# A change to a kernel

A Trainium2 kernel in raw Bass. Each change is traced through the code before it is run; then its result is given, and at the end why.

## The inputs

From the reference program:

~~~python
kernel_name = 'mk_hybrid_d1_jaxref_r4_156df9'
~~~

The reference program's inputs, by name, type and shape:

~~~text
L0_attn_a_x: float32 [2, 2048, 256]
L0_attn_a_Wq: float32 [16, 256, 16]
L0_attn_a_Wk: float32 [16, 256, 16]
L0_attn_a_Wv: float32 [16, 256, 16]
L0_attn_b_in_proj_w: float32 [8, 1024, 256]
L0_attn_b_conv_w: float32 [8, 512, 1, 4]
L0_attn_b_conv_b: float32 [8, 512]
L0_attn_b_out_proj_w: float32 [8, 256, 512]
L0_attn_b_router_w1: float32 [128, 256]
L0_attn_b_router_w2: float32 [8, 128]
L0_ffn_weight: float32 [256, 256]
~~~

## The kernel

This version passes the check below. Parts that the changes do not touch are left out, as marked.

~~~python
from contextlib import ExitStack
import numpy as np
import concourse.bass as bass
from concourse import mybir
# ... lines 5 to 10 stand in the diff
P = 128
BATCH, SEQ, EMB = 2, 2048, 256
TOK = BATCH * SEQ
TILES = TOK // P
SBLK = TOK // 512
KC = EMB // P
HEADS, DH = 16, 16
GRP = 4
NGRP = HEADS // GRP
QBLK = SEQ // 512
KTILES = SEQ // P
EXPERTS, INNER, TAPS, RH = 8, 512, 4, 128
# ... lines 23 to 25 left out
NEG = -1e30
# ... lines 27 to 31 left out
PICKS = 2
NBLK = (PICKS * TOK - EXPERTS) // P + EXPERTS
BLK_COLS = NBLK + NBLK % 2
PAD = TAPS - 1
PIECE = 512
X_JOBS, JOBS = TAPS * KC, TAPS * KC + KC + KC
W_COLS = JOBS * 2 * PIECE
W_PIECES = 4
W_DMAS = W_PIECES + 1
class Chain:
    def __init__(self, eng, sem, base=0):
        self.eng, self.sem, self.base, self.n = eng, sem, base, 0
    def __call__(self, ins):
        ins.then_inc(self.sem, 1)
        self.n += 1
        self.eng.wait_ge(self.sem, self.base + self.n)
XN_SLOTS = 3
class NormBuffers:
    def __init__(self, env, keep):
        sem = env["sem"]
# ... lines 52 to 60 left out
        self.counted = sem("norm_counted")
# ... lines 62 to 67 left out
class Norm:
    def __init__(self, env, name, base):
        sem = env["sem"]
        self.env, self.res, self.b, self.base = env, env["res"], env["norm"], base
        self.high_done_s, self.low_done_s = sem(name + "_n_high"), sem(name + "_n_low")
    def place(self, sb, ps, banks, used=None, per=1, ps_t=None):
        self.used, self.per, self.banks = used, per, banks
        self.xt_hi = sb("xt_hi", [P, 2, KC, 512], F32R)
        self.xt_lo = sb("xt_lo", [P, 2, KC, 512], F32R)
        self.ps_t = ps("ps_t", [P, banks, KC, 512]) if ps_t is None else ps_t
    def moments(self, dve, i):
        n, first = self.base + i, i % SBLK * 4
        if n >= SBLK:
            dve.wait_ge(self.b.root_done, n - SBLK + 1)
        for t in range(4):
            ins = dve.bn_stats(self.b.stats[:, first + t], self.res[:, first + t, :])
        ins.then_inc(self.b.counted, 1)
    def root_of(self, pool, i, blocks):
        s, n, first = self.b, self.base + i, i % SBLK * 4
        last, tiles = n + blocks - 1, slice(first, first + 4 * blocks)
        link = Chain(pool, s.root_chain, s.links)
# ... lines 89 to 91 left out
        pool.wait_ge(s.counted, last + 1)
# ... lines 93 to 154 left out
def load_piece(sp, env, e, job, win_t, wout_t, taps_t):
    par = job % 2
    raw, taps, loaded = env["raw"][:, par], env["raw_taps"][:, par], env["piece_loaded"][par]
# ... lines 158 to 170 left out
def pieces_loaded(e, job):
    n, per = job // 2, 2 * X_JOBS // 2 + (JOBS - X_JOBS) // 2
# ... lines 173 to 176 left out
def expand_piece(pool, env, e, job):
    par = job % 2
    n = e * JOBS + job
    ones = env["ones"][:, 0:1].to_broadcast([P, PIECE])
# ... lines 181 to 190 left out
def phase_project(nc, env, consts, x, wq_t, wk_t, wv_t, wf_t, qk_parts):
    with ExitStack() as ctx:
        def sb(name, shape, dt=F32):
            return ctx.enter_context(nc.sbuf_tensor("pj_" + name, shape, dt))
        def ps(name, shape):
            return ctx.enter_context(nc.psum_tensor("pj_" + name, shape, F32))
        def sem(name):
            return env["sem"]("pj_" + name)
# ... lines 199 to 213 left out
        norm = Norm(env, "pj", 0)
# ... lines 215 to 377 left out
    out, pending, wait = [], None, 0
# ... lines 379 to 403 left out
    at = made = 0
# ... lines 405 to 411 left out
        mine = []
# ... lines 413 to 417 left out
        before = 2 if mine else 3
# ... lines 419 to 429 left out
            order.append(("add",) + tiles[x - 2][:2])
        if final and x in NORM_AHEAD:
# ... lines 432 to 434 left out
def phase_attention(nc, env, qk_parts, max_rows, following, win_t, wout_t, taps_t):
    with ExitStack() as ctx:
        def sb(name, shape, dt=F32):
            return ctx.enter_context(nc.sbuf_tensor("at_" + name, shape, dt))
        sem = env["sem"]
        ident, identb, mask_q, mask_k = env["ident"], env["identb"], env["mask_q"], env["mask_k"]
# ... lines 441 to 456 left out
        ps_s = ctx.enter_context(nc.psum_tensor("at_ps_s", [P, S_BANKS, 512], F32))
# ... lines 458 to 472 left out
        negated, nm_ready, lift_chain, placed = sem("at_negated"), sem("at_nm_ready"), sem("at_lift_chain"), sem("at_placed")
# ... lines 474 to 481 left out
        with nc.Block() as block:
# ... lines 483 to 645 left out
            def _(act):
                def turn(g, order):
                    s = n = k = 0
                    turn_slot = 0
                    for step in order:
                        kind, b, q = step[:3]
# ... lines 652 to 674 left out
            def _(dve):
# ... lines 676 to 689 left out
                def place(b, q, made):
                    dve.wait_ge(slot_read, made)
                    dve.tensor_copy(qb[b][QK_ROWS:S_ROWS, :, q * 512:(q + 1) * 512],
                                    lift_row[QK_ROWS:S_ROWS, :].unsqueeze(1).to_broadcast([MAX_ROWS, GRP, 512]))\
                       .then_inc(placed, 1)
                dve.sem_inc(placed, 1)
                k = n = through = 0
                for step in prologue:
                    kind, b, q = step[:3]
# ... lines 699 to 702 left out
                    elif kind == "lift":
                        fetch(k % 2, n, k)
                        n += 1
                        through = k + 1
# ... lines 707 to 709 left out
                def turn(g, order):
                    k = n_lift = n_turn = through = 0
                    for step in order:
                        kind, b, q = step[:3]
                        made = g * n_slot + n_pro + k
# ... lines 715 to 724 left out
                        elif kind == "lift":
                            fetch(k % 2, g * n_block + pro_lifts + n_lift, made)
                            n_lift += 1
                            through = k + 1
                        elif kind == "place":
                            place(b, q, g * n_slot + n_pro + through)
                        elif kind == "turn":
                            dve.wait_ge(slot_made, made + 1)
# ... lines 733 to 738 left out
                            through = k + 1
                            n_turn += 1
                        elif kind == "add":
                            dve.wait_ge(slot_read, g * n_slot + n_pro + through)
                            r = res[:, tile0:tile0 + 4, bass.ts(g, GRP * DH)]
                            dve.tensor_tensor(r, r, gain[:].rearrange("p t h d -> p t (h d)"), ALU.add).then_inc(added, 1)
# ... lines 745 to 748 left out
def load_expert(sp, env, e, conv_b):
    par = e % 2
    buf, loaded = env["w_buf"], env["w_loaded"][par]
    n = W_COLS // W_PIECES
    for k in range(W_PIECES):
# ... lines 754 to 762 stand in the diff
        def ps(n, shape):
            return ctx.enter_context(nc.psum_tensor("rt_" + n, shape, F32))
        def sem(n):
            return env["sem"]("rt_" + n)
        ident, ones, res = env["ident"], env["ones"], env["res"]
        w_tern, scale = env["w_tern"], env["scale"]
        w1_raw = sb("w1_raw", [P, KC, RH])
# ... lines 770 to 802 stand in the diff
        rows_g, rows_w, rows_s = env["rows_g"], env["rows_w"], env["rows_s"]
        need, side, upto, final = env["need"], env["side"], env["upto"], env["final"]
        last_i = sb("last_i", [P, SBLK], mybir.dt.int32)
        loaded, w1_hi_done, w1_lo_done = sem("loaded"), sem("w1_hi"), sem("w1_lo")
        made, added, silu_done, logit = sem("made"), sem("added"), sem("silu"), sem("logit")
        norm.place(sb, ps, 2, made)
# ... lines 809 to 822 stand in the diff
            @block.sync
            def _(sp):
# ... lines 825 to 830 stand in the diff
                for b in range(BATCH):
                    sp.dma_start(xn_d[b * (PAD + SEQ):b * (PAD + SEQ) + PAD, :], zrow[0:PAD, :]).then_inc(res_stored, 16)
                sp.dma_start(res_d[TOK:TOK + P, :], zrow[:]).then_inc(res_stored, 16)
                rv = res_d[0:TOK, :].rearrange("(n p) d -> p n d", p=P)
                for i in range(SBLK):
                    n = norm.base + SBLK + i
                    sp.wait_ge(norm.b.normed, n + 1)
                    b, first = divmod(i * 512, SEQ)
                    row = b * (PAD + SEQ) + PAD + first
                    dst = xn_d[row:row + 512, :].rearrange("(t p) d -> p t d", p=P)
# ... lines 841 to 853 stand in the diff
                pool.memset(zrow[:], 0.0).then_inc(zeroed, 1)
# ... lines 855 to 882 stand in the diff
                    act.wait_ge(made, SBLK + i + 1)
                    if i > 1:
                        act.wait_ge(logit, i - 1)
# ... lines 886 to 892 stand in the diff
                        norm.apply(act, n + 3, True)
                    if n + 1 < 2 * SBLK:
                        norm.high(act, n + 1)
                    if n >= SBLK:
# ... lines 897 to 904 stand in the diff
                norm.moments(dve, SBLK - 1)
                norm.low(dve, 0)
                for n in range(2 * SBLK):
                    if n + 1 < 2 * SBLK:
                        norm.low(dve, n + 1)
                    if n < SBLK:
                        dve.wait_ge(made, n + 1)
                        r = res[:, 4 * n:4 * n + 4, :]
                        dve.scalar_tensor_tensor(out=r, in0=ps_f[:], scalar=scale[:, 0:1], in1=r,
                                                 op0=ALU.mult, op1=ALU.add).then_inc(added, 1)
                        dve.wait_ge(added, n + 1)
                        norm.moments(dve, SBLK + n)
                    if n == 0:
                        dve.wait_ge(w1_hi_done, 1)
                        dve.tensor_tensor(w1_lo[:], w1_raw[:], w1_hi[:].bitcast(F32), ALU.subtract).then_inc(w1_lo_done, 1)
                    if SBLK <= n + 3 < 2 * SBLK:
                        before = n + 3 - SBLK
                        if before >= XN_SLOTS:
# ... lines 923 to 1019 stand in the diff
                norm.turn(pe, 1)
                for n in range(2 * SBLK):
                    i = n - SBLK
                    norm.wait_parts(pe, n)
                    hi, lo = norm.xt_hi[:, n % 2], norm.xt_lo[:, n % 2]
# ... lines 1025 to 1032 left out
                    else:
# ... lines 1034 to 1038 left out
                        for c in range(KC):
                            for a, b in ((w1_hi, hi), (w1_hi, lo), (w1_lo, hi)):
                                ins = pe.matmul(ps_r[:], a[:, c], b[:, c], start=(k == 0), stop=(k == 3 * KC - 1))
                                k += 1
                    ins.then_inc(made, 1)
                    if n + 2 < 2 * SBLK:
                        norm.turn(pe, n + 2)
                    if i >= 0:
                        pe.wait_ge(silu_done, i + 1)
# ... lines 1048 to 1065 stand in the diff
                pe.sem_inc(summed, 1)
def phase_mixture(nc, env, norm, conv_b, out):
    with ExitStack() as ctx:
        def sb(n, shape, dt=F32):
            return ctx.enter_context(nc.sbuf_tensor("mx_" + n, shape, dt))
        def ps(n, shape):
            return ctx.enter_context(nc.psum_tensor("mx_" + n, shape, F32))
        def sem(n):
            return env["sem"]("mx_" + n)
# ... lines 1075 to 1083 stand in the diff
        x_in = sb("x_in", [P, INNER])
        x_act, z_act = sb("x_act", [P, 2, INNER]), sb("z_act", [P, 2, INNER])
        a_hi = sb("a_hi", [P, CCH, P], F32R)
        a_lo = sb("a_lo", [P, CCH, P], F32R)
        y = [sb(f"y{j}", [P, EMB]) for j in range(2)]
        ps_xz, ps_ho = ps("ps_xz", [P, 2, 2, INNER]), ps("ps_ho", [P, 4, 512])
        ps_x, ps_z = ps_xz[:, 0], ps_xz[:, 1]
        ps_h = ps_ho[:, 0:2].rearrange("p a (n t) -> p (a n) t", t=P)
        ps_a = ps_ho[:, 2].rearrange("p (n t) -> p n t", t=P)
        ps_y = ps_ho[:, 3].rearrange("p (a n) -> p a n", a=2)
        res, w_tern, scale = env["res"], env["w_tern"], env["scale"]
        ps_f = ps_ho[:].rearrange("p (k a) (b n) -> p k (a b) n", k=2, b=2)
# ... lines 1096 to 1102 stand in the diff
        gated, a_turned, a_high, a_low = sem("gated"), sem("a_turned"), sem("a_high"), sem("a_low")
        y_out, y_added = sem("y_out"), sem("y_added")
        with nc.Block() as block:
            @block.sync
            def _(sp):
                sp.sem_inc(done, 1)
                for e in range(EXPERTS):
                    if e > 1:
                        sp.wait_ge(done, sp.value_load(upto[0:1, e - 2:e - 1], min_val=1, max_val=NBLK + 1))
# ... lines 1112 to 1115 left out
                for i in range(SBLK):
                    sp.wait_ge(y_added, sp.value_load(final[0:1, i:i + 1], min_val=16, max_val=NBLK * 16))
                    sp.dma_start(res[:, 4 * i:4 * i + 4, :], rv[:, 4 * i:4 * i + 4, :]).then_inc(loaded[i], 16)
# ... lines 1119 to 1123 left out
            @block.gpsimd
            def _(pool):
# ... lines 1126 to 1135 stand in the diff
                                            bass.IndirectOffsetOnAxis(rows_w[:, b:b + 1], 0)).then_inc(w_got[b % 4], 16)
                def spread(b):
                    pool.wait_ge(y_out, b + 1)
                    if b:
# ... lines 1140 to 1145 stand in the diff
                    if b + NG < NBLK:
                        fetch(b + NG)
# ... lines 1148 to 1155 left out
            def _(pe):
                def turn(b):
                    pe.wait_ge(fetched[b % NG], (b // NG + 1) * TAPS * 16)
# ... lines 1159 to 1190 left out
                def project_out(b, base):
# ... lines 1192 to 1194 left out
                    for c in range(CCH):
                        at = base + (X_JOBS + KC + c // 2) * 2 * PIECE + (c % 2) * EMB
# ... lines 1197 to 1203 left out
                base = None
                for b in range(NBLK + 1):
                    before, live = base, b < NBLK
                    if live:
                        ready = pe.value_load(need[0:1, b:b + 1], min_val=1, max_val=EXPERTS)
                        base = pe.value_load(side[0:1, b:b + 1], min_val=0, max_val=1) * W_COLS
# ... lines 1210 to 1284 left out
            def _(dve):
# ... lines 1286 to 1291 left out
                for b in range(NBLK + 1):
                    if b:
                        base = dve.value_load(side[0:1, b - 1:b], min_val=0, max_val=1)
# ... lines 1295 to 1298 left out
                        dve.tensor_tensor(x_in[:], ps_x[:, (b - 1) % 2], bias, ALU.add).then_inc(biased, 1)
# ... lines 1300 to 1303 left out
                    if b:
# ... lines 1305 to 1307 left out
                        dve.tensor_tensor(a_lo[:], ps_a, a_hi[:].bitcast(F32), ALU.subtract).then_inc(a_low, 1)
                    if b + 1 < NBLK:
                        low(b + 1)
                for i in range(SBLK):
                    dve.wait_ge(loaded[i], 16)
                    norm.moments(dve, i)
                norm.low(dve, 0)
                for i in range(SBLK):
                    if i + 1 < SBLK:
                        norm.low(dve, i + 1)
                    dve.wait_ge(made, i + 1)
                    r = res[:, 4 * i:4 * i + 4, :]
# ... lines 1320 to 1326 stand in the diff
            return ctx.enter_context(nc.sbuf_tensor("sb_" + name, shape, dt))
        env = {"sem": lambda name: ctx.enter_context(nc.semaphore(name))}
# ... lines 1329 to 1335 stand in the diff
            env[name] = keep(name, [P, n], dt)
        env["res"] = keep("res", [P, TILES, EMB])
        env["const_loaded"], env["const_dmas"] = env["sem"]("const_loaded"), len(consts)
        env["w_tern"], env["scale"] = keep("w_tern", [P, KC, EMB], F32R), keep("scale", [P, 1])
        env["norm"] = NormBuffers(env, keep)
        norm_mid, norm_last = Norm(env, "mid", SBLK), Norm(env, "last", 3 * SBLK)
        with ExitStack() as attention:
            def for_attention(name, shape, dt=F32):
                return attention.enter_context(nc.sbuf_tensor(name, shape, dt))
# ... lines 1345 to 1347 left out
            env["qk_loaded"] = [env["sem"](f"qk_loaded{b}") for b in range(BATCH)]
# ... lines 1349 to 1354 left out
                env[name] = [env["sem"](f"{name}{j}") for j in range(2)]
            for name in ("piece_made", "piece_done"):
                env[name] = env["sem"](name)
            phase_attention(nc, env, qk_parts, max_rows, norm_mid, win_t, wout_t, taps_t)
        with ExitStack() as mixture:
            def for_mixture(name, shape, dt=F32):
# ... lines 1361 to 1373 stand in the diff
    import ml_dtypes
    import concourse.bacc as bacc
    from concourse.bass_utils import run_bass_kernel_spmd
    def heads_out(w):
        return np.ascontiguousarray(np.asarray(w).transpose(1, 0, 2).reshape(EMB, HEADS * DH))
    def t(w):
# ... lines 1380 to 1385 stand in the diff
    arrays = {
        "x": np.asarray(L0_attn_a_x), "wq_t": heads_out(L0_attn_a_Wq), "wk_t": heads_out(L0_attn_a_Wk),
        "wv_t": heads_out(L0_attn_a_Wv), "win_t": t(L0_attn_b_in_proj_w),
        "taps_t": t(np.asarray(L0_attn_b_conv_w).reshape(EXPERTS, INNER, TAPS)), "conv_b": np.asarray(L0_attn_b_conv_b),
        "wout_t": t(L0_attn_b_out_proj_w), "w1_t": t(L0_attn_b_router_w1), "w2_t": t(L0_attn_b_router_w2),
# ... lines 1391 to 1397 stand in the diff
    out = nc.dram_tensor("out", (BATCH, SEQ, EMB), F32, kind="ExternalOutput").ap()
    transformer(nc, **args, out=out)
    return run_bass_kernel_spmd(nc, [arrays], core_ids=[0]).results[0]["out"]
~~~

## The check

Each version is built for the chip and then run in the instruction-level simulator with its race detector on. The run must end, and the outputs must be finite and agree with the reference within bounds. A version can fail by a data race, a semaphore race, a deadlock, NaN or inf, wrong values, a read of memory that it has not written, or a refusal by the build. The simulator fills memory that was never written with NaN and refuses most reads of bytes that still belong to an earlier tile.

## Change 1, to the kernel above

~~~diff
--- before.py
+++ after.py
@@ -5,6 +5,7 @@
 F32 = mybir.dt.float32
 F32R = mybir.dt.float32r
 BF16 = mybir.dt.bfloat16
+F16 = mybir.dt.float16
 ALU = mybir.AluOpType
 ACT = mybir.ActivationFunctionType
 AX = mybir.AxisListType
@@ -754,9 +755,16 @@
         sp.dma_start(buf[:, par, k * n:(k + 1) * n].bitcast(F32), env["wexp"][e, :, k * n:(k + 1) * n])\
           .then_inc(loaded, 16)
     sp.dma_start(env["b_buf"][:, par], conv_b[e:e + 1].to_broadcast([P, INNER])).then_inc(loaded, 16)
+def fetch_rows(pool, env, b):
+    got, rows_g = env["got"], env["rows_g"]
+    for i in range(TAPS):
+        pool.indirect_dma_start(got[:, b % 2, i * EMB:(i + 1) * EMB], None, env["xn_d"],
+                                bass.IndirectOffsetOnAxis(rows_g[:, b:b + 1], 0),
+                                element_offset=i * EMB).then_inc(env["fetched"][b % 2], 16)
 ROWS = PICKS * TILES
-CHUNK = 8
-def phase_middle(nc, env, norm, w1_t, w2_t, upper, conv_b):
+CHUNK = 16
+TOTALS = EXPERTS + SBLK
+def phase_middle(nc, env, norm, w1_t, w2_t, upper, prefix, conv_b):
     with ExitStack() as ctx:
         def sb(n, shape, dt=F32):
             return ctx.enter_context(nc.sbuf_tensor("rt_" + n, shape, dt))
@@ -770,33 +778,35 @@
         w1_hi = sb("w1_hi", [P, KC, RH], F32R)
         w1_lo = sb("w1_lo", [P, KC, RH], F32R)
         w2 = sb("w2", [P, EXPERTS])
-        above = sb("above", [P, P])
+        above, ones_b = sb("above", [P, P], BF16), sb("ones_b", [P, P], BF16)
+        tiles_before = sb("tiles_before", [P, 2, TILES * EXPERTS + TOTALS], BF16)
+        counts = sb("counts", [P, 2, P], BF16)
         zrow = sb("zrow", [P, EMB])
         rh = sb("rh", [P, 2, 512])
         lg = sb("lg", [P, TILES, EXPERTS])
         ex = sb("ex", [P, TILES, EXPERTS])
         idx = sb("idx", [P, TILES, EXPERTS])
         cand = sb("cand", [P, TILES, EXPERTS])
-        pick = sb("pick", [P, PICKS, TILES, EXPERTS])
+        pick = sb("pick", [P, PICKS, TILES, EXPERTS], BF16)
         both = sb("both", [P, TILES, EXPERTS])
         wide2 = rh[:, 0].rearrange("p (k t e) -> p k t e", k=PICKS, e=EXPERTS)
-        m1, m2 = sb("m1", [P, TILES]), sb("m2", [P, TILES])
-        w_tok = sb("w_tok", [P, ROWS])
-        w_row = sb("w_row", [ROWS, P])
-        HALF = TILES // 2
-        cum = sb("cum", [P, 2, HALF + TILES, EXPERTS])
-        few = sb("few", [P, 2, EXPERTS])
+        m0, m1, m2 = sb("m0", [P, TILES]), sb("m1", [P, TILES]), sb("m2", [P, TILES])
+        few = sb("few", [P, 3, EXPERTS])
         few_i = sb("few_i", [P, 2, EXPERTS], mybir.dt.int32)
-        incl = sb("incl", [P, 2, 4 + EXPERTS])
+        later, fewer = sb("later", [P, EXPERTS, EXPERTS]), sb("fewer", [P, EXPERTS, EXPERTS])
+        blocks, base, incl = few[:, 0], few[:, 1], few[:, 2]
         pos = sb("pos", [P, TILES, EXPERTS])
         at = sb("at", [P, ROWS])
-        at_i = sb("at_i", [P, 3, ROWS], mybir.dt.int32)
-        slot, blk = sb("slot", [P, ROWS]), sb("blk", [P, ROWS])
-        cols, rows = sb("cols", [P, P]), sb("rows", [P, ROWS])
+        spent = cand[:].bitcast(mybir.dt.int32).rearrange("p t e -> p (t e)")
+        at_i = spent[:, 0:2 * ROWS].rearrange("p (k n) -> p k n", k=2)
+        tok_i = spent[:, 0:2 * BLK_COLS].rearrange("p (k n) -> p k n", k=2)
+        slot, blk, token = sb("slot", [P, ROWS], F16), sb("blk", [P, ROWS], F16), sb("token", [P, ROWS], F16)
+        cols = sb("cols", [P, P, CHUNK], F16)
+        numbers = sb("numbers", [P, BLK_COLS])
         spare = sb("spare", [P, 1])
-        on_slot = sb("on_slot", [P, 2, CHUNK, P], F32R)
-        on_blk = sb("on_blk", [P, 2, CHUNK, BLK_COLS], F32R)
-        listed = sb("listed", [P, 5, BLK_COLS])
+        on_slot = env["got"][:].bitcast(F16).rearrange("p a (n r) -> p a n r", r=CHUNK)
+        on_blk = sb("on_blk", [P, 2, BLK_COLS, CHUNK], F16)
+        listed = sb("listed", [P, 6, BLK_COLS])
         owner = sb("owner", [P, BLK_COLS, EXPERTS])
         own = sb("own", [P, BLK_COLS])
         own_i = sb("own_i", [P, BLK_COLS], mybir.dt.int32)
@@ -809,14 +819,14 @@
         ps_f = ps("ps_f", [P, 4, EMB])
         ps_r = ps("ps_r", [P, 512])
         ps_l = ps("ps_l", [P, TILES, EXPERTS])
-        ps_k = norm.ps_t[:, 0, 0].rearrange("p (k t e) -> p k t e", k=2, e=EXPERTS)
-        ps_w = ps_f[:, 0:2].rearrange("p a n -> p (a n)")
+        ps_c = norm.ps_t[:, 0, 0, 0:2 * P].rearrange("p (h n) -> p h n", h=2)
+        ps_k, ps_n = norm.ps_t[:, 0, 1, 0:TILES * EXPERTS], norm.ps_t[:, 1, 0, 0:TOTALS]
         ps_s = ps_f[:, 2:4].rearrange("p a n -> p (a n)")
         shifted, exp_done = sem("shifted"), sem("exp")
         chain, idx_done, zeroed = sem("chain"), sem("idx"), sem("zeroed")
         xn_stored, res_stored, w_stored = [sem(f"xn_stored{j}") for j in range(XN_SLOTS)], env["res_stored"], env["w_stored"]
-        picked, ranked, w_made, w_turned, w_kept = sem("picked"), sem("ranked"), sem("w_made"), sem("w_turned"), sem("w_kept")
-        placed, slots_made, blks_made, summed = sem("placed"), sem("slots_made"), sem("blks_made"), sem("summed")
+        picked, counted, counts_kept, ranked = sem("picked"), sem("counted"), sem("counts_kept"), sem("ranked")
+        w_kept, chunks_made, summed, rows_listed = sem("w_kept"), sem("chunks_made"), sem("summed"), sem("rows_listed")
         chunks_used = sem("chunks_used")
         xn = env["norm"].xn
         with nc.Block() as block:
@@ -825,6 +835,7 @@
                 sp.dma_start(w1_raw[:], w1_t.rearrange("(c p) n -> p c n", p=P)).then_inc(loaded, 16)
                 sp.dma_start(w2[:], w2_t).then_inc(loaded, 16)
                 sp.dma_start(above[:], upper).then_inc(loaded, 16)
+                sp.dma_start(tiles_before[:], prefix.rearrange("h p n -> p h n")).then_inc(loaded, 16)
                 load_expert(sp, env, 0, conv_b)
                 xn_d, res_d = env["xn_d"], env["res_d"]
                 sp.wait_ge(zeroed, 1)
@@ -841,13 +852,9 @@
                     sp.dma_start(dst, xn[:, n % XN_SLOTS]).then_inc(xn_stored[n % XN_SLOTS], 16)
                     sp.dma_start(rv[:, 4 * i:4 * i + 4, :], res[:, 4 * i:4 * i + 4, :]).then_inc(res_stored, 16)
                 sp.wait_ge(w_kept, 1)
-                sp.dma_start(env["w_d"], w_row[:]).then_inc(w_stored, 16)
+                sp.dma_start(env["w_d"], ex[:].rearrange("p t e -> p (t e)")).then_inc(w_stored, 16)
                 load_expert(sp, env, 1, conv_b)
-                for j in range(XN_SLOTS):
-                    first = norm.base + SBLK
-                    sp.wait_ge(xn_stored[j], sum(n % XN_SLOTS == j for n in range(first, first + SBLK)) * 16)
                 sp.wait_ge(res_stored, (BATCH + 1 + SBLK) * 16)
-                sp.wait_ge(w_stored, 16)
             @block.gpsimd
             def _(pool):
                 norm.root_of(pool, SBLK - 1, 1)
@@ -855,28 +862,29 @@
                 norm.root_of(pool, SBLK, 2)
                 pool.iota(idx[:], pattern=[[0, TILES], [1, EXPERTS]], base=0, channel_multiplier=0,
                           allow_small_or_imprecise_dtypes=True).then_inc(idx_done, 1)
-                pool.iota(cols[:], pattern=[[1, P]], base=0, channel_multiplier=0,
+                pool.iota(cols[:], pattern=[[1, P], [0, CHUNK]], base=0, channel_multiplier=0,
+                          allow_small_or_imprecise_dtypes=True).then_inc(idx_done, 1)
+                pool.iota(numbers[:], pattern=[[1, BLK_COLS]], base=0, channel_multiplier=0,
+                          allow_small_or_imprecise_dtypes=True).then_inc(idx_done, 1)
+                pool.iota(later[:], pattern=[[1, EXPERTS], [-1, EXPERTS]], base=0, channel_multiplier=0,
                           allow_small_or_imprecise_dtypes=True).then_inc(idx_done, 1)
                 for k in range(PICKS):
-                    sign = 1 - 2 * k
-                    pool.iota(rows[:, k * TILES:(k + 1) * TILES], pattern=[[sign * P, TILES]], base=sign,
-                              channel_multiplier=sign, allow_small_or_imprecise_dtypes=True).then_inc(idx_done, 1)
+                    for b in range(BATCH):
+                        sign, first = 1 - 2 * b, k * TILES + b * KTILES
+                        pool.iota(token[:, first:first + KTILES], pattern=[[sign * P, KTILES]], base=sign,
+                                  channel_multiplier=sign, allow_small_or_imprecise_dtypes=True).then_inc(idx_done, 1)
                 pool.iota(spare[:], pattern=[[0, 1]], base=TOK, channel_multiplier=1,
                           allow_small_or_imprecise_dtypes=True).then_inc(idx_done, 1)
-                pool.memset(cum[:, :, 0:HALF, :], 0.0).then_inc(idx_done, 1)
-                pool.memset(incl[:, :, 0:4], 0.0).then_inc(idx_done, 1)
+                pool.memset(ones_b[:], 1.0).then_inc(idx_done, 1)
                 for i in range(SBLK + 2, 2 * SBLK, 2):
                     norm.root_of(pool, i, 2)
-                pool.wait_ge(placed, 1)
-                pool.wait_ge(idx_done, 7)
-                for c in range(ROWS // CHUNK):
-                    if c > 1:
-                        pool.wait_ge(chunks_used, c - 1)
-                    for k in range(1, CHUNK, 2):
-                        r = c * CHUNK + k
-                        ins = pool.tensor_scalar(on_blk[:, c % 2, k], cols[:, 0:BLK_COLS], blk[:, r:r + 1], rows[:, r:r + 1],
-                                                 ALU.is_equal, ALU.mult)
-                    ins.then_inc(blks_made, 1)
+                for j in range(XN_SLOTS):
+                    first = norm.base + SBLK
+                    pool.wait_ge(xn_stored[j], sum(n % XN_SLOTS == j for n in range(first, first + SBLK)) * 16)
+                pool.wait_ge(res_stored, (BATCH + 1 + SBLK) * 16)
+                pool.wait_ge(rows_listed, 1)
+                for b in range(2):
+                    fetch_rows(pool, env, b)
             @block.scalar
             def _(act):
                 def silu(i):
@@ -886,7 +894,7 @@
                     act.activation(rh[:, i % 2], ps_r[:], ACT.Silu).then_inc(silu_done, 1)
                 norm.apply(act, 2, True)
                 norm.high(act, 0)
-                act.wait_ge(loaded, 48)
+                act.wait_ge(loaded, 64)
                 act.activation(w1_hi[:], w1_raw[:], ACT.Copy).then_inc(w1_hi_done, 1)
                 for n in range(2 * SBLK):
                     if n + 3 < SBLK:
@@ -897,8 +905,6 @@
                         silu(n - SBLK)
                 act.wait_ge(shifted, 1)
                 act.activation(ex[:], cand[:], ACT.Exp).then_inc(exp_done, 1)
-                act.wait_ge(w_turned, 1)
-                act.activation(w_row[:], ps_w[0:ROWS, 0:P], ACT.Copy).then_inc(w_kept, 1)
             @block.vector
             def _(dve):
                 link = Chain(dve, chain)
@@ -923,97 +929,90 @@
                             dve.wait_ge(xn_stored[(norm.base + n + 3) % XN_SLOTS], before // XN_SLOTS * 16)
                         norm.apply(dve, n + 3)
                 dve.wait_ge(logit, SBLK)
-                dve.wait_ge(idx_done, 7)
+                dve.wait_ge(idx_done, 10)
                 def wide(a):
                     return a[:].unsqueeze(2).to_broadcast([P, TILES, EXPERTS])
-                def choose(out, top):
-                    link(dve.tensor_reduce(top[:], lg[:], AX.X, ALU.max))
-                    link(dve.tensor_tensor(out, lg[:], wide(top), ALU.not_equal))
-                    link(dve.scalar_tensor_tensor(out=out, in0=out, scalar=float(EXPERTS), in1=idx[:],
+                def choose(k, logits, top):
+                    link(dve.tensor_reduce(top[:], logits, AX.X, ALU.max))
+                    link(dve.tensor_tensor(cand[:], logits, wide(top), ALU.not_equal))
+                    link(dve.scalar_tensor_tensor(out=cand[:], in0=cand[:], scalar=float(EXPERTS), in1=idx[:],
                                                   op0=ALU.mult, op1=ALU.add))
-                    link(dve.tensor_reduce(m2[:], out, AX.X, ALU.min))
-                    link(dve.tensor_tensor(out, out, wide(m2), ALU.is_equal))
-                link(dve.tensor_copy(lg[:], ps_l[:]))
-                link(dve.tensor_reduce(m1[:], lg[:], AX.X, ALU.max))
-                dve.tensor_tensor(cand[:], lg[:], wide(m1), ALU.subtract).then_inc(shifted, 1)
-                dve.wait_ge(shifted, 1)
-                choose(pick[:, 0], m1)
-                link(dve.scalar_tensor_tensor(out=lg[:], in0=pick[:, 0], scalar=NEG, in1=lg[:],
+                    link(dve.tensor_reduce(m2[:], cand[:], AX.X, ALU.min))
+                    dve.tensor_tensor(pick[:, k], cand[:], wide(m2), ALU.is_equal).then_inc(picked, 1)
+                    dve.wait_ge(picked, k + 1)
+                choose(0, ps_l[:], m0)
+                link(dve.scalar_tensor_tensor(out=lg[:], in0=pick[:, 0], scalar=NEG, in1=ps_l[:],
                                               op0=ALU.mult, op1=ALU.add))
-                choose(pick[:, 1], m1)
-                dve.tensor_tensor(both[:], pick[:, 0], pick[:, 1], ALU.add).then_inc(picked, 1)
-                dve.wait_ge(picked, 1)
+                choose(1, lg[:], m1)
+                dve.tensor_tensor(cand[:], ps_l[:], wide(m0), ALU.subtract).then_inc(shifted, 1)
+                dve.wait_ge(counted, 1)
+                dve.tensor_copy(counts[:], ps_c).then_inc(counts_kept, 1)
+                link(dve.tensor_tensor(both[:], pick[:, 0], pick[:, 1], ALU.add))
                 dve.wait_ge(exp_done, 1)
                 link(dve.tensor_tensor(ex[:], ex[:], both[:], ALU.mult))
-                link(dve.tensor_reduce(m1[:], ex[:], AX.X, ALU.add))
-                link(dve.reciprocal(m2[:], m1[:]))
-                link(dve.tensor_tensor(ex[:], ex[:], wide(m2), ALU.mult))
-                link(dve.tensor_tensor(wide2, pick[:], ex[:].unsqueeze(1).to_broadcast([P, PICKS, TILES, EXPERTS]),
-                                       ALU.mult))
-                dve.tensor_reduce(w_tok[:], wide2.rearrange("p k t e -> p (k t) e"), AX.X, ALU.add).then_inc(w_made, 1)
-                dve.wait_ge(w_made, 1)
-                dve.wait_ge(ranked, 2)
-                link(dve.tensor_copy(cum[:, 0, HALF:, :], ps_k[:, 1]))
-                for n in range(5):
-                    d, a, z = 1 << n, n % 2, 1 - n % 2
-                    link(dve.tensor_tensor(cum[:, z, HALF:, :], cum[:, a, HALF:, :],
-                                           cum[:, a, HALF - d:HALF + TILES - d, :], ALU.add))
-                total = cum[:, 1, HALF + TILES - 1, :]
-                link(dve.tensor_scalar(few_i[:, 0], total, float(P - 1), None, ALU.add))
+                dve.wait_ge(ranked, 1)
+                link(dve.tensor_scalar(few_i[:, 0], ps_n[:, 0:EXPERTS], float(P - 1), None, ALU.add))
                 link(dve.tensor_scalar(few_i[:, 1], few_i[:, 0], 7, None, ALU.logical_shift_right))
-                link(dve.tensor_copy(few[:, 1], few_i[:, 1]))
-                link(dve.tensor_scalar(few[:, 0], few[:, 1], 1.0, None, ALU.max))
-                link(dve.tensor_copy(incl[:, 0, 4:], few[:, 0]))
-                for n in range(3):
-                    d, a, z = 1 << n, n % 2, 1 - n % 2
-                    link(dve.tensor_tensor(incl[:, z, 4:], incl[:, a, 4:], incl[:, a, 4 - d:4 + EXPERTS - d], ALU.add))
-                link(dve.tensor_tensor(few[:, 1], incl[:, 1, 4:], few[:, 0], ALU.subtract))
-                link(dve.tensor_tensor(pos[:], ps_k[:, 0], cum[:, 1, HALF - 1:HALF + TILES - 1, :], ALU.add))
-                link(dve.scalar_tensor_tensor(out=pos[:], in0=few[:, 1].unsqueeze(1).to_broadcast([P, TILES, EXPERTS]),
-                                              scalar=float(P), in1=pos[:], op0=ALU.mult, op1=ALU.add))
+                link(dve.tensor_scalar(blocks, few_i[:, 1], 1.0, None, ALU.max))
+                link(dve.scalar_tensor_tensor(out=fewer[:], in0=later[:], scalar=0.0,
+                                              in1=blocks.unsqueeze(1).to_broadcast([P, EXPERTS, EXPERTS]),
+                                              op0=ALU.is_gt, op1=ALU.mult))
+                link(dve.tensor_reduce(base, fewer[:], AX.X, ALU.add))
+                link(dve.scalar_tensor_tensor(out=pos[:], in0=base.unsqueeze(1).to_broadcast([P, TILES, EXPERTS]),
+                                              scalar=float(P), in1=ps_k.rearrange("p (t e) -> p t e", e=EXPERTS),
+                                              op0=ALU.mult, op1=ALU.add))
                 link(dve.tensor_tensor(wide2, pick[:], pos[:].unsqueeze(1).to_broadcast([P, PICKS, TILES, EXPERTS]),
                                        ALU.mult))
                 link(dve.tensor_reduce(at[:], wide2.rearrange("p k t e -> p (k t) e"), AX.X, ALU.add))
                 link(dve.tensor_copy(at_i[:, 0], at[:]))
                 link(dve.tensor_scalar(at_i[:, 1], at_i[:, 0], 7, None, ALU.logical_shift_right))
-                dve.tensor_copy(blk[:], at_i[:, 1]).then_inc(placed, 1)
-                link(dve.tensor_scalar(at_i[:, 2], at_i[:, 0], P - 1, None, ALU.bitwise_and))
-                link(dve.tensor_copy(slot[:], at_i[:, 2]))
+                link(dve.tensor_copy(blk[:], at_i[:, 1]))
+                link(dve.scalar_tensor_tensor(out=slot[:], in0=blk[:], scalar=-float(P), in1=at[:],
+                                              op0=ALU.mult, op1=ALU.add))
                 for c in range(ROWS // CHUNK):
+                    mine = slice(c * CHUNK, (c + 1) * CHUNK)
+                    def each(a, n):
+                        return a[:, mine].unsqueeze(1).to_broadcast([P, n, CHUNK])
                     if c > 1:
                         dve.wait_ge(chunks_used, c - 1)
-                    for k in range(CHUNK):
-                        r = c * CHUNK + k
-                        if k % 2 == 0:
-                            dve.tensor_scalar(on_blk[:, c % 2, k], cols[:, 0:BLK_COLS], blk[:, r:r + 1], rows[:, r:r + 1],
-                                              ALU.is_equal, ALU.mult)
-                        ins = dve.tensor_scalar(on_slot[:, c % 2, k], cols[:], slot[:, r:r + 1], None, ALU.is_equal)
-                    ins.then_inc(slots_made, 1)
-                dve.wait_ge(summed, 1)
-                v, row, second, late, empty = (listed[:, k] for k in range(5))
-                signed = ps_s[:, 0:BLK_COLS]
-                link(dve.tensor_scalar(late, signed, -1.0, None, ALU.mult))
-                link(dve.tensor_tensor(v, signed, late, ALU.max))
-                link(dve.tensor_scalar(row, v, -1.0, 0.0, ALU.add, ALU.max))
-                link(dve.tensor_scalar(late, row, float(SEQ), float(PAD), ALU.is_ge, ALU.mult))
-                link(dve.tensor_tensor(rows_g[:], row, late, ALU.add))
-                link(dve.tensor_scalar(second, signed, 0.0, float(TOK), ALU.is_lt, ALU.mult))
-                link(dve.tensor_tensor(rows_w[:], row, second, ALU.add))
-                link(dve.tensor_scalar(empty, v, 0.5, spare[:, 0:1], ALU.is_lt, ALU.mult))
-                link(dve.tensor_tensor(rows_s[:], row, empty, ALU.add))
-                link(dve.tensor_tensor(owner[:], incl[:, 1, 4:].unsqueeze(1).to_broadcast([P, BLK_COLS, EXPERTS]),
-                                       cols[:, 0:BLK_COLS].unsqueeze(2).to_broadcast([P, BLK_COLS, EXPERTS]), ALU.is_le))
+                    dve.tensor_tensor(on_slot[:, c % 2], cols[:], each(slot, P), ALU.is_equal)
+                    link(dve.tensor_tensor(on_blk[:, c % 2], cols[:, 0:BLK_COLS], each(blk, BLK_COLS), ALU.is_equal))
+                    dve.tensor_tensor(on_blk[:, c % 2], on_blk[:, c % 2], each(token, BLK_COLS), ALU.mult)                       .then_inc(chunks_made, 1)
+                link(dve.tensor_tensor(incl, base, blocks, ALU.add))
+                owners = [P, BLK_COLS, EXPERTS]
+                link(dve.tensor_tensor(owner[:], incl.unsqueeze(1).to_broadcast(owners),
+                                       numbers[:].unsqueeze(2).to_broadcast(owners), ALU.is_le))
                 link(dve.tensor_reduce(own[:], owner[:], AX.X, ALU.add))
                 link(dve.tensor_scalar(own[:], own[:], float(EXPERTS - 1), None, ALU.min))
-                link(dve.tensor_scalar(need[:], own[:], 1.0, None, ALU.add))
+                dve.wait_ge(summed, 1)
+                v, row, second, tok, inside, empty = (listed[:, k] for k in range(6))
+                signed = ps_s[:, 0:BLK_COLS]
+                dve.tensor_scalar(second, signed, 0.0, float(SEQ + PAD), ALU.is_lt, ALU.mult)
+                link(dve.tensor_scalar(v, signed, -1.0, None, ALU.mult))
+                link(dve.tensor_tensor(v, signed, v, ALU.max))
+                link(dve.tensor_scalar(row, v, -1.0, 0.0, ALU.add, ALU.max))
+                dve.tensor_tensor(rows_g[:], row, second, ALU.add).then_inc(rows_listed, 1)
+                link(dve.tensor_reduce(m1[:], ex[:], AX.X, ALU.add))
+                link(dve.reciprocal(m2[:], m1[:]))
+                dve.tensor_tensor(ex[:], ex[:], wide(m2), ALU.mult).then_inc(w_kept, 1)
+                link(dve.tensor_scalar(second, signed, 0.0, float(SEQ), ALU.is_lt, ALU.mult))
+                link(dve.tensor_tensor(tok, row, second, ALU.add))
+                dve.tensor_scalar(empty, v, 0.5, spare[:, 0:1], ALU.is_lt, ALU.mult)
+                link(dve.tensor_copy(tok_i[:, 0], tok))
+                link(dve.tensor_tensor(rows_s[:], tok, empty, ALU.add))
+                link(dve.tensor_scalar(tok_i[:, 1], tok_i[:, 0], P - 1, None, ALU.bitwise_and))
+                link(dve.tensor_copy(inside, tok_i[:, 1]))
+                link(dve.scalar_tensor_tensor(out=inside, in0=inside, scalar=TILES * EXPERTS - EXPERTS / P, in1=own[:],
+                                              op0=ALU.mult, op1=ALU.add))
+                link(dve.scalar_tensor_tensor(out=rows_w[:], in0=tok, scalar=EXPERTS / P, in1=inside,
+                                              op0=ALU.mult, op1=ALU.add))
+                dve.tensor_scalar(need[:], own[:], 1.0, None, ALU.add)
                 link(dve.tensor_copy(own_i[:], own[:]))
                 link(dve.tensor_scalar(side[:], own_i[:], 1, None, ALU.bitwise_and))
-                link(dve.tensor_scalar(upto[:], incl[:, 1, 4:], 1.0, None, ALU.add))
-                through = cum[:, 1, HALF:, EXPERTS - 1].rearrange("p (i t) -> p i t", t=4)[:, :, 3]
-                link(dve.tensor_scalar(last_i[:], through, float(P - 1), None, ALU.add))
+                link(dve.tensor_scalar(upto[:], incl, 1.0, None, ALU.add))
+                link(dve.tensor_scalar(last_i[:], ps_n[:, EXPERTS:TOTALS], float(P - 1), None, ALU.add))
                 link(dve.tensor_scalar(last_i[:], last_i[:], 7, None, ALU.logical_shift_right))
-                link(dve.tensor_scalar(final[:], last_i[:], incl[:, 1, 4 + EXPERTS - 2:4 + EXPERTS - 1], 16.0,
-                                       ALU.add, ALU.mult))
+                link(dve.tensor_scalar(final[:], last_i[:], incl[:, EXPERTS - 2:EXPERTS - 1], 16.0, ALU.add, ALU.mult))
             @block.tensor
             def _(pe):
                 norm.turn(pe, 0)
@@ -1048,18 +1047,27 @@
                         for t in range(4):
                             ins = pe.matmul(ps_l[:, 4 * i + t], rh[:, i % 2, t * P:(t + 1) * P], w2[:], start=True, stop=True)
                         ins.then_inc(logit, 1)
-                pe.wait_ge(picked, 1)
-                flat = both[:].rearrange("p t e -> p (t e)")
-                for k, w in enumerate((above, ones)):
-                    pe.matmul(norm.ps_t[:, 0, 0, k * TILES * EXPERTS:(k + 1) * TILES * EXPERTS], w[:], flat, start=True, stop=True).then_inc(ranked, 1)
-                pe.wait_ge(w_made, 1)
-                pe.transpose(ps_w[0:ROWS, 0:P], w_tok[:], ident[:]).then_inc(w_turned, 1)
+                pe.wait_ge(picked, PICKS)
+                pe.wait_ge(idx_done, 10)
+                flat = pick[:].rearrange("p k t e -> p k (t e)")
+                for h in range(2):
+                    for k in range(PICKS):
+                        ins = pe.matmul(ps_c[:, h], flat[:, k, h * P:(h + 1) * P], ones_b[:], start=(k == 0),
+                                        stop=(k == PICKS - 1))
+                ins.then_inc(counted, 1)
+                for k in range(PICKS):
+                    pe.matmul(ps_k, above[:], flat[:, k], start=(k == 0), stop=False)
+                pe.wait_ge(counts_kept, 1)
+                for h in range(2):
+                    pe.matmul(ps_k, counts[:, h], tiles_before[:, h, 0:TILES * EXPERTS], start=False, stop=(h == 1))
+                for h in range(2):
+                    ins = pe.matmul(ps_n, counts[:, h], tiles_before[:, h, TILES * EXPERTS:], start=(h == 0), stop=(h == 1))
+                ins.then_inc(ranked, 1)
                 for c in range(ROWS // CHUNK):
-                    pe.wait_ge(slots_made, c + 1)
-                    pe.wait_ge(blks_made, c + 1)
+                    pe.wait_ge(chunks_made, c + 1)
                     for k in range(CHUNK):
                         r = c * CHUNK + k
-                        ins = pe.matmul(ps_s[:, 0:BLK_COLS], on_slot[:, c % 2, k], on_blk[:, c % 2, k],
+                        ins = pe.matmul(ps_s[:, 0:BLK_COLS], on_slot[:, c % 2, :, k], on_blk[:, c % 2, :, k],
                                         start=(r == 0), stop=(r == ROWS - 1))
                     ins.then_inc(chunks_used, 1)
                 pe.wait_ge(chunks_used, ROWS // CHUNK)
@@ -1075,9 +1083,9 @@
         ident, w_buf, b_buf = env["ident"], env["w_buf"], env["b_buf"]
         rows_g, rows_w, rows_s = env["rows_g"], env["rows_w"], env["rows_s"]
         need, side, upto, final = env["need"], env["side"], env["upto"], env["final"]
-        xn_d, res_d, w_d = env["xn_d"], env["res_d"], env["w_d"].rearrange("r (p a) -> (r p) a", a=1)
+        res_d, w_d = env["res_d"], env["w_d"].rearrange("r (p a) -> (r p) a", a=1)
         NG = 2
-        got = [sb(f"got{j}", [P, TAPS * EMB]) for j in range(NG)]
+        got = [env["got"][:, j] for j in range(NG)]
         w_slot = [sb(f"w_slot{j}", [P, 1]) for j in range(4)]
         h_hi = sb("h_hi", [P, 2, TAPS * KC, P], F32R)
         h_lo = sb("h_lo", [P, 2, TAPS * KC, P], F32R)
@@ -1096,7 +1104,7 @@
         made, added, stored = sem("made"), sem("added"), sem("stored")
         loaded = [sem(f"loaded{n}") for n in range(SBLK)]
         norm.place(sb, ps, 2, made, 1, ps_xz)
-        fetched = [sem(f"fetched{j}") for j in range(NG)]
+        fetched = env["fetched"]
         w_got, w_ready, done = [sem(f"w_got{j}") for j in range(4)], sem("w_ready"), sem("done")
         turned, h_high, h_low = sem("turned"), sem("h_high"), sem("h_low")
         x_made, z_made, biased, x_silu, z_silu = sem("x_made"), sem("z_made"), sem("biased"), sem("x_silu"), sem("z_silu")
@@ -1126,10 +1134,7 @@
                 def fetch(b):
                     if b >= NG:
                         pool.wait_ge(turned, b - NG + 1)
-                    for i in range(TAPS):
-                        pool.indirect_dma_start(got[b % NG][:, i * EMB:(i + 1) * EMB], None, xn_d,
-                                                bass.IndirectOffsetOnAxis(rows_g[:, b:b + 1], 0),
-                                                element_offset=i * EMB).then_inc(fetched[b % NG], 16)
+                        fetch_rows(pool, env, b)
                     if b > 3:
                         pool.wait_ge(y_out, b - 3)
                     pool.indirect_dma_start(w_slot[b % 4][:], None, w_d,
@@ -1140,6 +1145,7 @@
                         pool.wait_ge(y_added, b * 16)
                     pool.indirect_dma_start(res_d, bass.IndirectOffsetOnAxis(rows_s[:, b:b + 1], 0), y[b % 2][:], None,
                                             compute_op=ALU.add).then_inc(y_added, 16)
+                pool.wait_ge(env["w_stored"], 16)
                 for b in range(NG):
                     fetch(b)
                 for b in range(NBLK):
@@ -1320,7 +1326,7 @@
                     dve.scalar_tensor_tensor(out=r, in0=ps_f[:, i % 2], scalar=scale[:, 0:1], in1=r,
                                              op0=ALU.mult, op1=ALU.add).then_inc(added, 1)
 def transformer(nc, x, wq_t, wk_t, wv_t, win_t, taps_t, conv_b, wout_t, w1_t, w2_t, wf_t,
-                identity, identity_b, mask_q, mask_k, max_rows, ones, upper, out):
+                identity, identity_b, mask_q, mask_k, max_rows, ones, upper, prefix, out):
     qk_parts = nc.dram_tensor("qk_parts", [2, 3, EMB, TOK], BF16, kind="Internal").ap()
     with ExitStack() as ctx:
         def keep(name, shape, dt=F32):
@@ -1329,7 +1335,7 @@
         env["wexp"] = nc.dram_tensor("wexp", [EXPERTS, P, W_COLS], F32, kind="Internal").ap()
         env["xn_d"] = nc.dram_tensor("xn_d", [BATCH * (PAD + SEQ), EMB], F32, kind="Internal").ap()
         env["res_d"] = nc.dram_tensor("res_d", [TOK + P, EMB], F32, kind="Internal").ap()
-        env["w_d"] = nc.dram_tensor("w_d", [ROWS, P], F32, kind="Internal").ap()
+        env["w_d"] = nc.dram_tensor("w_d", [P, TILES * EXPERTS], F32, kind="Internal").ap()
         consts = {"ident": (identity, F32, P), "ones": (ones, F32, P), "identb": (identity_b, BF16, P),
                   "mask_q": (mask_q, BF16, P), "mask_k": (mask_k, BF16, P)}
         for name, (_, dt, n) in consts.items():
@@ -1361,13 +1367,15 @@
                 return mixture.enter_context(nc.sbuf_tensor(name, shape, dt))
             env["w_buf"] = for_mixture("w_buf", [P, 2, W_COLS], F32R)
             env["b_buf"] = for_mixture("b_buf", [P, 2, INNER])
+            env["got"] = for_mixture("got", [P, 2, TAPS * EMB])
+            env["fetched"] = [env["sem"](f"fetched{j}") for j in range(2)]
             for name in ("rows_g", "rows_w", "rows_s"):
                 env[name] = for_mixture(name, [P, BLK_COLS], mybir.dt.uint32)
             for name, n in (("need", BLK_COLS), ("side", BLK_COLS), ("upto", EXPERTS), ("final", SBLK)):
                 env[name] = for_mixture(name, [P, n], mybir.dt.int32)
             env["w_loaded"] = [env["sem"](f"w_loaded{j}") for j in range(2)]
             env["res_stored"], env["w_stored"] = env["sem"]("res_stored"), env["sem"]("w_stored")
-            phase_middle(nc, env, norm_mid, w1_t, w2_t, upper, conv_b)
+            phase_middle(nc, env, norm_mid, w1_t, w2_t, upper, prefix, conv_b)
             phase_mixture(nc, env, norm_last, conv_b, out)
 def kernel(L0_attn_a_x, L0_attn_a_Wq, L0_attn_a_Wk, L0_attn_a_Wv, L0_attn_b_in_proj_w, L0_attn_b_conv_w,
            L0_attn_b_conv_b, L0_attn_b_out_proj_w, L0_attn_b_router_w1, L0_attn_b_router_w2, L0_ffn_weight):
@@ -1380,6 +1388,13 @@
         return np.ascontiguousarray(np.swapaxes(np.asarray(w), -1, -2))
     bf16 = ml_dtypes.bfloat16
     above = np.triu(np.ones((P, P), np.float32), 1)
+    before_tiles = np.zeros((TILES, EXPERTS, TILES * EXPERTS + TOTALS), np.float32)
+    for tile in range(TILES):
+        for e in range(EXPERTS):
+            before_tiles[tile, e, (tile + 1) * EXPERTS + e:TILES * EXPERTS:EXPERTS] = 1.0
+            before_tiles[tile, e, TILES * EXPERTS + e] = 1.0
+        before_tiles[tile, EXPERTS - 1, TILES * EXPERTS + EXPERTS + tile // 4:] = 1.0
+    before_tiles = before_tiles.reshape(2, P, TILES * EXPERTS + TOTALS)
     rows = np.zeros((3, GRP, GRP, SEQ), np.float32)
     for h in range(GRP):
         rows[:, h, h] = 1.0
@@ -1391,7 +1406,7 @@
         "wf_t": t(L0_ffn_weight), "identity": np.eye(P, dtype=np.float32), "identity_b": np.eye(P).astype(bf16),
         "mask_q": (NEG * above).astype(bf16), "mask_k": (NEG * above.T).astype(bf16),
         "max_rows": rows.reshape(MAX_ROWS, GRP, SEQ).astype(bf16), "ones": np.ones((P, P), np.float32),
-        "upper": above,
+        "upper": above.astype(bf16), "prefix": before_tiles.astype(bf16),
     }
     nc = bacc.Bacc("TRN2", target_bir_lowering=False, num_devices=1)
     args = {n: nc.dram_tensor(n, a.shape, mybir.dt.from_np(a.dtype), kind="ExternalInput").ap() for n, a in arrays.items()}
~~~

### Trace

1. The diff in order.
   - F16 is added.
   - `fetch_rows` is new: it uses `got`, `xn_d`, `rows_g` and `fetched[b % 2]`. CHUNK becomes 16 and TOTALS is 16.
   - The `rt_` tensors are reshaped: `pick`, `above` and `counts` are bf16, the one-hots are f16, `at_i`/`tok_i` lie over `cand`, and `on_slot` lies over `got`.
   - The PSUM views `ps_c`, `ps_k` and `ps_n` sit in `norm.ps_t`.
   - SP loads `tiles_before`, stores `ex` to `w_d`, and loses its `xn_stored` and `w_stored` waits.
   - Pool gets new iotas, the `xn_stored` and `res_stored` waits, and two early fetches.
   - ACT waits for `loaded` 64 and loses the `w_row` copy.
   - The DVE and PE routing is rewritten.
   - In the mixture, `got` and `fetched` come from env, and Pool waits for `w_stored`.
   - The host adds `prefix`, and `w_d` becomes [128,256].

2. Constants. TOK=4096, TILES=32, ROWS=64, SBLK=8. NBLK=(8192-8)//128+8=71, so BLK_COLS=72. There are four chunks of 16. `idx_done` gets idx, cols, numbers and later (4), token 2x2 (4), spare (1) and ones_b (1), which is 10. `loaded` gets w1, w2, above and tiles_before, which is 64. Both counts agree with their waits.

3. Are the narrow values exact? `token` for b=0 runs 1..2048 and for b=1 -1..-2048; f16 holds integers to 2048. `blk`<72 and `slot`<128. `counts` is at most 128, exact in bf16. Each (slot, block) pair receives at most one token, and the sum is in fp32 PSUM. The values are exact.

4. PSUM. `ps_t` is [P,2,2,512]: `ps_c` is in bank (0,0), `ps_k` in (0,1), `ps_n` in (1,0). The group for h=0 in `ps_c` finishes both of its matmuls before h=1 starts and clears bits, which the Trainium skill's "PSUM — Partial Sum Buffer" page permits, since it clears bits and not data. `ps_k` opens once with k=0; the five later matmuls use `start=False`, and no other start hits that bank. DVE reads `ps_c` after `counted` while PE writes `ps_k` in another bank. `ps_n` is read after `ranked`. No collision.

5. Prefix sums. `counts[:, h]` has K=(tile, expert) for 16 tiles, and `before_tiles` reshaped to (2,128,272) has the same order. Row (tile,e) marks tiles tile+1.. of the same expert, then the total, then expert 7 from group tile//4. `later`[i,j]=i-j, so `base[i]` sums `blocks[j]` for j<i. These give the old positions.

6. Row numbers. v=|signed| and row=max(v-1,0). `rows_g` adds 2051 for batch 1, the padded batch pitch. `rows_w` = tok/16 + own + inside*(256-1/16) = inside*256 + tile*8 + own, the address in `w_d` [128,256]. For tok=2177: inside=1, tile=17, giving 256+136+own. The arithmetic holds. The gathers of empty slots address token 0, in bounds.

7. Does the alias over `cand` break a reader? ACT reads `cand` for Exp after `shifted`; DVE waits `exp_done` before any `at_i` write. 2*64=128 and 2*72=144 both fit in 256 elements. `tok_i` comes after `at_i` is dead. Closed by `dve.wait_ge(exp_done, 1)`.

8. Does `got` get overwritten while PE reads `on_slot`? 2*1024 fp32 is 2*2048 f16, viewed as 2x128x16. Chunk 2 waits `chunks_used` 1, chunk 3 waits 2. The fetches need `rows_listed`, after `summed`, after `chunks_used` 4. Ordered.

9. Same-engine DVE hazards. `second` is issued unlinked, followed by three linked instructions before `rows_g` reads it. `on_slot` precedes a linked op and the increment of `chunks_made`. `empty` is followed by a linked copy before `rows_s`. `need` and `own_i` only read `own`. `wide2` and `at` are linked throughout. No stale read appears.

10. xn data. Pool waits all `xn_stored[j]` totals and `res_stored` (2+1+8)*16 before fetching, covering the pad rows too. In the mixture `fetch(0)` and `fetch(1)` skip the rows, and PE expects (0+1)*4*16=64 on `fetched[0]`, which four DMAs give. b=2 follows `turned` 1 and raises it to 128. These counts match.

11. The w store. SP does `sp.wait_ge(w_kept, 1)`, then `sp.dma_start(env["w_d"], ex...)` with `w_stored`, and the block then waits only for `res_stored`. The DRAM reader is covered: Pool waits `w_stored` 16 in the mixture. But is the source `ex` safe? `ex` is an `rt_` tensor, freed when `phase_middle` leaves its ExitStack, and the removed `sp.wait_ge(w_stored, 16)` held that exit until the read was over.

12. Who takes those bytes? Counting from the base common to `rt_` and `mx_` (env tensors lie before both): w1_raw, w1_hi and w1_lo 3072; w2 32; above and ones_b 512; tiles_before 2*272*2=1088; counts 512; zrow 1024; rh 4096; lg 1024. So `ex` is at 11360..12384. In the mixture: four `w_slot` of 4 bytes (up to 128 if padded), `h_hi` 2*8*128*4=8192, then `h_lo` from 8208 to 16400. `ex` falls inside `h_lo`, in its first half of 4096 bytes (8208..12304), even with padding.

13. Is the first `h_lo` write ordered after the w store? The first printed PE wait in `turn(0)` is `fetched[0]` 64, from gathers issued after `rows_listed`, which comes before `w_kept`. Their completion says nothing about the store; the Trainium skill's "DMA: Bandwidth & Descriptors" page says only the full semaphore count shows a DMA has finished, and no queue order replaces it. The `w_stored` wait is on Pool alone inside the mixture, and Pool's early work (w fetches) feeds only later steps. SP's `res_stored` concerns other DMAs. `load_expert(1)` follows on the same queue, but needs no completion of the store. Some DVE lines at the mixture's start are left out, and so is whatever the block exit does with outstanding DMAs.

14. Space. `got` 8192 bytes moves out of `mx_` to env; the f16 one-hots shrink the rest, and `cum` and `w_row` go. Growth is small.

15. Forecast. Values, counts and banks hold. The one open place is the SBUF read of `ex` by the w store against the mixture's DVE write of `h_lo` on the same bytes, with the only wait on `w_stored` placed on Pool in the next phase. On the printed lines a data race is the likeliest failure. In time the store may well have ended before the overwrite, so a detector that judges by timing, or an exit that drains DMAs, would let it pass.

Verdict before the run: it fails with a data race (chance of passing: 46 in 100).

### Result

The version failed with a data race.

~~~text
RaceCondition: Single-core race (core 0)
WRITE(mx_h_lo) without proper synchronization with prior op READ(rt_ex) that updates w_stored to 16, but this WRITE only waited on w_stored >= 0. The prior op is SDMA packets on HWDGE queue of SP (qSPDynamicHW) engines 0,1,2,3,4,5,6,7,8,9,10,11,12,13,14,15 (#431 on engine 0).
Prior Instruction I-15238 :  SP DMACopy wait:S[rt_w_kept]>=1 out=[dt.float32@w_d_set:[[256, 128], [1, 256]]] in=[dt.float32@rt_ex_set:[[256, 128], [1, 256]]] queue=qSPDynamicHW mode=Copy oob_is_err=True cce_op=AluOpType.bypass single_packet=False ant_dge_precooked=True  update:S[w_stored]+=16
Current Instruction I-37389 : DVE TensorTensor wait:S[mx_h_high]>=1 out=[dt.float32r@mx_h_lo_set:[[2048, 128], [1, 1024]]] in=[dt.float32@mx_ps_ho_set:[[2048, 128], [1, 1024]], dt.float32@mx_h_hi_set:[[2048, 128], [1, 1024]]] op=AluOpType.subtract  update:S[mx_h_low]++1
~~~

## Trying a fix

Steps 11 to 13 found it: the SP store reading `rt_ex` raises `w_stored` to 16, while DVE writes `mx_h_lo` having waited only for `w_stored` >= 0. A repair must hold the phase exit until that read ends; SP's deleted wait did, covering every later user.

~~~diff
--- before.py
+++ after.py
@@ -856,4 +856,5 @@
                 load_expert(sp, env, 1, conv_b)
                 sp.wait_ge(res_stored, (BATCH + 1 + SBLK) * 16)
+                sp.wait_ge(w_stored, 16)
             @block.gpsimd
             def _(pool):
~~~

The single store to `w_d` gives exactly 16, so SP's wait ends, and the middle block then closes only after `ex` has been read, as in the version that passed. The early gathers stay safe: `got`, `rows_g` and `fetched` outlive the phase. No bytes are added and no deadlock is visible. The remaining risk is a wrong value or a race later in the mixture, hidden because the first run stopped at this write. Chance of passing: 88 in 100.

The patched version passed the check.

The run confirms that `sp.wait_ge(w_stored, 16)` closes the reported race, and that no further fault hid behind it in the check; the patched version was not run on a chip. The patch cures the fault. It rests on the other engines waiting for SP at the block's end, which no printed line shows and which the passing run bears out for this write. Holding the phase exit is not the only repair, although the try says that a repair must do so: a DVE wait for `w_stored` before its first `h_lo` write would order that write too. The patch gives up the overlap of the store's end with the mixture's start, so the change's `pool.wait_ge(env["w_stored"], 16)` becomes redundant.

## Why change 1 failed

The deciding rule is on the Trainium skill's "DMA: Bandwidth & Descriptors" page: the full completion count shows that a DMA has finished, and that covers reading its source; here the DVE write waited neither for that count nor for anything that follows it. Before the change, SP's wait at the phase end protected the source's bytes, which were then those of `w_row` and not of `ex`. Pool's wait in the mixture orders Pool's weight gathers, not the DVE write. On a chip a late store could send `h_lo` values to `w_d` as weights.

The trace in hindsight. Steps 11 to 13 decided it: the removed wait, the byte overlap and the missing order were all found. The offsets recount correctly, but step 12 is false in placing all of `ex` in the first half of `h_lo` even without padding: there its last 80 bytes, 12304..12384, lie in the second half.

Step 4 is false in "the five later matmuls use `start=False`": with PICKS=2 there are three, one from `above` and two from `counts`. Step 14 is false in "the f16 one-hots shrink the rest". The halved element size is offset by the doubled CHUNK, so `on_slot` still spans 8192 bytes, saved only by lying over `got`, and `on_blk` still takes 4608, while `cols` grows from 512 to 4096.

Step 13 left open DVE's omitted opening lines and the block exit. The first run settles both for the checker: neither ordered this write after the store.

To carry over. When a change removes a DMA's completion wait or moves it into a later phase on one engine, check the DMA's source buffer as well as its destination: if the source is freed at the phase end, every write to the reused bytes needs order after the DMA's read, which for a compute engine means after that completion.
